# A change to a kernel

A Trainium2 kernel in raw Bass. Each change is traced through the code before it is run; then its result is given, and at the end why.

## The inputs

From the reference program:

~~~python
kernel_name = 'mk_xattn_ffn_d2_seqx_r4_22eaa5'
~~~

The reference program's inputs, by name, type and shape:

~~~text
x: float32 [4, 1024, 256]
ctx_1024: float32 [4, 77, 256]
mask_1x1xSxS2_fk1: float32 [1, 1, 1024, 77]
mask_Bx1xSxS2_bk1: bool [4, 1, 1024, 77]
L0_xattn_wq_w: float32 [256, 256]
L0_xattn_wq_b: float32 [256]
L0_xattn_wk_w: float32 [256, 256]
L0_xattn_wk_b: float32 [256]
L0_xattn_wv_w: float32 [256, 256]
L0_xattn_wv_b: float32 [256]
L0_xattn_wo_w: float32 [256, 256]
L0_xattn_wo_b: float32 [256]
L0_ffn_router: float32 [256, 8]
L0_ffn_experts_gate: float32 [8, 256, 128]
L0_ffn_experts_up: float32 [8, 256, 128]
L0_ffn_experts_down: float32 [8, 128, 256]
L0_ffn_shared_gate: float32 [256, 256]
L0_ffn_shared_up: float32 [256, 256]
L0_ffn_shared_down: float32 [256, 256]
L1_xattn_Wq: float32 [256, 256]
L1_xattn_bq: float32 [256]
L1_xattn_Wk: float32 [256, 256]
L1_xattn_bk: float32 [256]
L1_xattn_Wv: float32 [256, 256]
L1_xattn_bv: float32 [256]
L1_xattn_Wo: float32 [256, 256]
L1_xattn_bo: float32 [256]
L1_ffn_ln1_g: float32 [256]
L1_ffn_ln1_b: float32 [256]
L1_ffn_w1: float32 [1024, 256]
L1_ffn_b1: float32 [1024]
L1_ffn_ln2_g: float32 [1024]
L1_ffn_ln2_b: float32 [1024]
L1_ffn_w2: float32 [256, 1024]
L1_ffn_b2: float32 [256]
~~~

## The kernel

This version passes the check below. Parts that the changes do not touch are left out, as marked.

~~~python
from contextlib import ExitStack
import numpy as np
import concourse.bass as bass
from concourse import mybir
F32 = mybir.dt.float32
F32R = mybir.dt.float32r
BF16 = mybir.dt.bfloat16
U8 = mybir.dt.uint8
ALU = mybir.AluOpType
ACT = mybir.ActivationFunctionType
AX = mybir.AxisListType
P = 128
B, SQ, D = 4, 1024, 256
SK = 77
HEADS, DH = 16, 16
G = D // P
HG = HEADS // G
T = B * SQ // P
TB = SQ // P
CK = -(-HG * SK // P)
LASTK = HG * SK - (CK - 1) * P
QH = P // 4
NE, TOPK, DE, DS = 8, 2, 128, 256
CH = NE + DS // P
ST = 4
NG = T // ST
GW = ST * P
HID = 1024
KH = HID // P
MLP_ROWS = ("g1", "c1", "b1", "g2", "c2", "b2")
EPS = 1e-5
NEG = -1e9
HUGE = 3e38
MAGIC = 1.5 * 2.0 ** 23
SCORE = DH ** -0.5
def piece(t, width):
    return bass.ds(t * width, width)
def hold(dve, sem, value, spare):
    dve.wait_ge(sem, value)
    dve.memset(spare, 0.0)
def count(eng, sem, n):
    if n > 0:
        eng.wait_ge(sem, n)
def lay_out_steps(step, lead, lag=0):
    for t in range(-lead, T + lag):
        step(t, t % 2, lambda k: 0 <= t + k < T)
def run_steps(eng, step, lead, lag=0):
    first, last = lag, T - lead
    some = lambda t: lambda k: 0 <= t + k < T
    for t in range(-lead, first):
        step(t, t % 2, some(t))
    pairs = (last - first) // 2
    with eng.Fori(0, pairs) as i:
        for u in range(2):
            step(2 * i + (first + u), (first + u) % 2, lambda k: True)
    for t in range(first + 2 * pairs, T + lag):
        step(t, t % 2, some(t))
NORM_STEPS = 8
def norm_variance(dve, sb, r, s_r):
    dve.tensor_scalar(r[:, 0, :], sb["mv"][:, :, 1], EPS, None, ALU.add).then_inc(s_r, 1)
def norm_root(act, r, s_r, s_sd):
    act.wait_ge(s_r, 1)
    act.activation(r[:, 1, :], r[:, 0, :], ACT.Sqrt).then_inc(s_sd, 1)
# ... lines 64 to 76 left out
def load_phase(nc, dram, sb):
    with ExitStack() as ctx:
        s_c = ctx.enter_context(nc.semaphore("const_step"))
# ... lines 80 to 82 left out
        def _(sp):
            sp.dma_start(sb["ctx"][:], rows(dram["ctx"])).then_inc(sb["att_in"][0], 16)
            sp.dma_start(sb["aw"][0][:], rows(dram["aw"][0])).then_inc(sb["att_in"][0], 16)
            for b in range(B):
                sp.dma_start(sb["x"][:, b * TB:(b + 1) * TB, :],
                             dram["x"][b].rearrange("(t p) d -> p t d", p=P)).then_inc(sb["x_in"][b], 16)
            sp.dma_start(sb["gu"][:], rows(dram["gu"])).then_inc(sb["moe_in"], 16)
            sp.dma_start(sb["dn"][:], rows(dram["dn"])).then_inc(sb["moe_in"], 16)
            sp.dma_start(sb["rt"][:], rows(dram["rt"])).then_inc(sb["moe_in"], 16)
            sp.dma_start(sb["aw"][1][:], rows(dram["aw"][1])).then_inc(sb["att_in"][1], 16)
            sp.dma_start(sb["m1"][:], rows(dram["m1"])).then_inc(sb["att_in"][1], 16)
        @block.scalar
        def _(act):
            for n in range(2):
                done = sb["att_in"][n]
                act.dma_start(sb["bqkv"][n][:], dram["bqkv"][n].rearrange("p (a g) -> p a g", g=G)).then_inc(done, 16)
                act.dma_start(sb["bo"][n][:], dram["bo"][n].broadcast_to([P, D])).then_inc(done, 16)
                if n == 0:
                    act.dma_start(sb["m0"][:], rows(dram["m0"])).then_inc(done, 16)
# ... lines 102 to 122 left out
def norm_and_keys_phase(nc, dram, sb, layer):
    with ExitStack() as ctx:
        sem = lambda n: ctx.enter_context(nc.semaphore(n + str(layer) + sb["tag"]))
        sbt = lambda n, s, d=F32: ctx.enter_context(nc.sbuf_tensor(n + sb["tag"], s, d))
# ... lines 127 to 140 left out
        pst = lambda n, s: ctx.enter_context(nc.psum_tensor(n + sb["tag"], s, F32))
        pk = pst("pk", [P, G, 512])
        pv = pst("pv", [P, 2, 3 * 512])
        po = pk[:, G - 1, :]
        aw, bqkv, bo = sb["aw"][layer], sb["bqkv"][layer], sb["bo"][layer]
        arrived = lambda eng: eng.wait_ge(sb["att_in"][layer], 16 * (5 if layer == 0 else 4))
        block = ctx.enter_context(nc.Block())
        per_head = lambda ap: ap.rearrange("p (h k) -> p h k", k=SK)
        every_head = lambda ap: ap.rearrange("p (a k) -> p a k", a=1).broadcast_to([P, HG, SK])
        own_rows = sb["hmask"][:].rearrange("p (h a) -> p h a", a=1).broadcast_to([P, HG, SK])
        of_batch = lambda b, g: every_head(kt[:, g, b * SK:(b + 1) * SK])
        raw = lambda n: sb[("w1", "w2")[n]][:].rearrange("p k n -> p (k n)")
        rounded = lambda n: sb[("q1", "q2")[n]][:].rearrange("p k n -> p (k n)")
        @block.sync
        def _(sp):
            if layer == 1:
                for name in ("w1", "w2"):
                    sp.dma_start(sb[name][:], dram[name].rearrange("(k p) n -> p k n", p=P)).then_inc(sb["w_in"], 16)
                for name in MLP_ROWS:
                    sp.dma_start(sb[name][:], dram[name].broadcast_to(list(sb[name].shape))).then_inc(sb["mlp_in"], 16)
        @block.gpsimd
        def _(pool):
            if layer == 0:
                pairs = sb["kmask"][:].rearrange("p c (h a) -> p c h a", a=1).broadcast_to([P, CK, HG, DH])
                pool.tensor_copy(sb["sel"][:].rearrange("p c (h d) -> p c h d", d=DH), pairs)
            pool.wait_ge(s_kc, G)
            for b in range(B):
                pool.tensor_tensor(per_head(sb["K"][:, b * G + 1, :]), of_batch(b, 1), own_rows, ALU.mult)
        @block.scalar
        def _(act):
            if layer == 1:
                norm_root(act, r, s_r, s_sd)
            arrived(act)
            for b in range(B):
                if b >= 2:
                    act.wait_ge(s_v, b - 1)
                for k in range(G):
                    c = sb["ctx"][:, k, b * SK:(b + 1) * SK].rearrange("p (a n) -> p a n", a=1)
                    act.activation(rep[b % 2][:, k, 0:HG * SK].rearrange("p (a n) -> p a n", n=SK),
                                   c.broadcast_to([P, HG, SK]), ACT.Copy)
                    act.activation(rep[b % 2][:, k, HG * SK:CK * P], sb["ctx"][:, k, 0:CK * P - HG * SK],
                                   ACT.Copy).then_inc(s_rep, 1)
                if layer == 1 and b == 1:
                    act.wait_ge(sb["w_in"], 2 * 16)
                    for n in range(2):
                        act.activation(rounded(n), raw(n), ACT.Abs, accum_out=rows[:, n:n + 1]).then_inc(s_abs, 1)
            if layer == 0:
                norm_root(act, r, s_r, s_sd)
            else:
                for n in range(2):
                    act.wait_ge(s_abs, 2)
                    act.wait_ge(s_clip, n + 1)
                    act.activation(rounded(n), raw(n), ACT.Copy, bias=-MAGIC)
        @block.vector
        def _(dve):
            def keys():
                for g in range(G):
                    dve.wait_ge(s_kt, g + 1)
                    dve.tensor_scalar(kt[:, g, :], pk[:, g, 0:B * SK], bqkv[:, 1, g:g + 1], SCORE,
                                      ALU.add, ALU.mult).then_inc(s_kc, 1)
            def values(b):
                if b == 0:
                    dve.wait_ge(s_kc, 1)
                dve.tensor_tensor(per_head(sb["K"][:, b * G, :]), of_batch(b, 0), own_rows, ALU.mult)
                dve.wait_ge(s_v, b + 1)
                own_pairs = sb["kmask"][:].rearrange("p c (h a) -> p c h a", a=1).broadcast_to([P, CK, HG, DH])
                for g in range(G):
                    V = sb["V"][:, b * G + g, :, :]
                    v = pv[:, b % 2, 0:CK * D].rearrange("p (c w) -> p c w", w=D)[:, :, g * P:(g + 1) * P]
                    last = dve.tensor_tensor(V.rearrange("p c (h d) -> p c h d", d=DH),
                                             v.rearrange("p c (h d) -> p c h d", d=DH), own_pairs, ALU.mult)
                last.then_inc(s_vb, 1)
            def weights():
                dve.wait_ge(s_tot, 1)
                dve.tensor_scalar(sb["wsi"][:], po[:, 0:2], 1.0 / (HID * D), 1e-5, ALU.mult, ALU.max).then_inc(s_q, 1)
                dve.wait_ge(s_q, 1)
                dve.reciprocal(wsc[:], sb["wsi"][:]).then_inc(s_q, 1)
                dve.wait_ge(s_q, 2)
                for n in range(2):
                    dve.tensor_scalar(raw(n), raw(n), wsc[:, n:n + 1], 1.0, ALU.mult, ALU.min).then_inc(s_q, 1)
                for n in range(2):
                    dve.wait_ge(s_q, 3 + n)
                    dve.tensor_scalar(raw(n), raw(n), -1.0, MAGIC, ALU.max, ALU.add).then_inc(s_clip, 1)
            def stats(b):
                dve.wait_ge(sb["x_in"][b], 16)
                for t in range(b * TB, (b + 1) * TB):
                    last = dve.bn_stats(st[:, t, :], sb["x"][:, t, :])
                last.then_inc(s_bn, 1)
            if layer == 1:
                norm_variance(dve, sb, r, s_r)
            arrived(dve)
            for k in range(G):
                last = dve.tensor_scalar(bvb[:, k, :], sb["ones"][:], bqkv[:, 2, k:k + 1], None, ALU.mult)
            last.then_inc(s_bvb, 1)
            dve.wait_ge(s_bo, 1)
            dve.tensor_tensor(bo[:], bo[:], po[:, 0:D], ALU.add).then_inc(s_bo, 1)
            if layer == 0:
                dve.tensor_scalar(sb["mask"][:, 0:TB, :], sb["m0"][:], NEG, None, ALU.mult).then_inc(s_m, 1)
            else:
                dve.tensor_scalar(sb["mask"][:], sb["m1"][:], 0.0, None, ALU.is_equal).then_inc(s_m, 1)
                dve.wait_ge(s_m, 1)
                dve.tensor_scalar(sb["mask"][:], sb["mask"][:], HUGE, NEG, ALU.mult, ALU.add)
            keys()
            if layer == 1:
                norm_factors(dve, sb, r, s_r, s_sd)
            for b in range(B):
                if layer == 1 and b == B - 1:
                    weights()
                values(b)
                if layer == 0:
                    stats(b)
            if layer == 0:
                dve.wait_ge(s_bn, B)
                for t in range(T):
                    last = dve.bn_aggr(sb["mv"][:, t, :], st[:, t, :])
                last.then_inc(s_bn, 1)
                dve.wait_ge(s_bn, B + 1)
                norm_variance(dve, sb, r, s_r)
                norm_factors(dve, sb, r, s_r, s_sd)
        @block.tensor
        def _(pe):
            pe.wait_ge(s_bvb, 1)
            for k in range(G):
                mm = pe.matmul(po[:, 0:D], bvb[:, k, :], aw[:, k, 3 * D:4 * D], start=(k == 0), stop=(k == G - 1))
            mm.then_inc(s_bo, 1)
            for g in range(G):
                if g == G - 1:
                    pe.wait_ge(s_bo, 2)
                for k in range(G):
                    mm = pe.matmul(pk[:, g, 0:B * SK], aw[:, k, D + g * P:D + (g + 1) * P], sb["ctx"][:, k, :],
                                   start=(k == 0), stop=(k == G - 1))
                mm.then_inc(s_kt, 1)
            for b in range(B):
                if layer == 1 and b == B - 1:
                    pe.wait_ge(s_kc, G)
                    pe.wait_ge(s_abs, 2)
                    pe.matmul(po[:, 0:2], sb["ones"][:], rows[:], start=True, stop=True).then_inc(s_tot, 1)
                pe.wait_ge(s_rep, G * (b + 1))
                if b >= 2:
                    pe.wait_ge(s_vb, b - 1)
                for c in range(CK):
                    for k in range(G):
                        mm = pe.matmul(pv[:, b % 2, c * D:(c + 1) * D], rep[b % 2][:, k, c * P:(c + 1) * P],
                                       aw[:, k, 2 * D:3 * D], start=(k == 0), stop=(k == G - 1))
                mm.then_inc(s_v, 1)
def attention_phase(nc, sb, layer):
    tag = sb["tag"]
    with ExitStack() as ctx:
        sem = lambda n: ctx.enter_context(nc.semaphore(n + tag))
        sbt = lambda n, s, d=F32: ctx.enter_context(nc.sbuf_tensor(n + tag, s, d))
        pst = lambda n, s, d=F32: ctx.enter_context(nc.psum_tensor(n + tag, s, d))
        (padded, logged, refined, normed, xt_ps, xt_sb, q_ps, q_sb, scored, masked, maxed, shifted, exped, pt_ps, pt_sb,
         weighed, recips, o_norm, projected, biased, added, stated) = (sem(n) for n in (
             "padded", "logged", "refined", "normed", "xt_ps", "xt_sb", "q_ps", "q_sb", "scored", "masked", "maxed", "shifted",
             "exped", "pt_ps", "pt_sb", "weighed", "recips", "o_norm", "projected", "biased", "added", "stated"))
        NS = HG * SK
        HS = NS // 2
        chunks = [(g, c) for g in range(G) for c in range(CK)]
        J = -(-len(chunks) // 4)
        pair = lambda n, s: [sbt(f"{n}{i}", s) for i in range(2)]
        xn, xt, q, ot, rc = (pair(n, [P, D]) for n in ("xn", "xt", "q", "ot", "rc"))
        rf = sbt("rf", [P, D])
        sm = pair("sm", [P, G, NS])
        mx = pair("mx", [P, G, HG])
        pr = pair("pr", [P, G, CK * P])
        pt = pair("pt", [P, G * CK, P])
        st = pair("st", [P, 6])
        pA = pst("pA", [P, 512])
        pO = pst("pO", [P, 512])
        pS = pst("pS", [P, 4, 512])
        pT = pst("pT", [P, 2, 512])
        block = ctx.enter_context(nc.Block())
        aw, bqkv, bo = sb["aw"][layer], sb["bqkv"][layer], sb["bo"][layer]
        X, K, V, sel, MV = sb["x"], sb["K"], sb["V"], sb["sel"], sb["mv"]
        of_chunks = lambda j: range(4 * j, min(4 * j + 4, len(chunks)))
        meets = lambda c, h: max(c * P, h * 2 * SK) < min((c + 1) * P, (h + 1) * 2 * SK)
        rounds = [[(c, h) for h in range(4) for c in (h + r,) if c < CK and meets(c, h)] for r in range(2)]
        @block.gpsimd
        def _(pool):
            for u in range(2):
                pool.memset(pr[u][:, :, NS:CK * P], 0.0).then_inc(padded, 1)
            def shift(t, u, g):
                pool.wait_ge(maxed, G * t + g + 1)
                heads = sm[u][:, g, :].rearrange("p (h k) -> p h k", k=SK)
                pool.tensor_tensor(heads, heads,
                                   mx[u][:, g, :].rearrange("p (h a) -> p h a", a=1).broadcast_to([P, HG, SK]),
                                   ALU.subtract).then_inc(shifted, 1)
            def bias(t):
                pool.wait_ge(normed, t + 1)
                pool.tensor_tensor(X[:, t, :], X[:, t, :], bo[:], ALU.add).then_inc(biased, 1)
            def step(t, u, has):
                if has(1):
                    shift(t + 1, 1 - u, 0)
                    shift(t + 1, 1 - u, 1)
                    bias(t + 1)
            lay_out_steps(step, 3, 1)
        @block.tensor
        def _(pe):
            def turn_x(t, u):
                pe.wait_ge(normed, t + 1)
                count(pe, xt_sb, t)
                for k in range(G):
                    mm = pe.transpose(pA[:, k * P:(k + 1) * P], xn[u][:, k * P:(k + 1) * P], sb["ident"][:])
                mm.then_inc(xt_ps, 1)
            def queries(t, u):
                pe.wait_ge(xt_sb, t + 1)
                count(pe, q_sb, t)
                for g in range(G):
                    for k in range(G):
                        mm = pe.matmul(pA[:, D + g * P:D + (g + 1) * P], aw[:, k, g * P:(g + 1) * P],
                                       xt[u][:, k * P:(k + 1) * P], start=(k == 0), stop=(k == G - 1),
                                       skip_group_check=True)
                mm.then_inc(q_ps, 1)
            def scores(t, u):
                pe.wait_ge(q_sb, t + 1)
                for g in range(G):
                    count(pe, masked, G * (t - 1) + g + 1)
                    for half in range(2):
                        own = slice(half * (P // 2), (half + 1) * (P // 2))
                        mm = pe.matmul(pS[:, 2 * g + half, 0:HS], q[u][own, g * P:(g + 1) * P],
                                       K[own, (t // TB) * G + g, half * HS:(half + 1) * HS], start=True, stop=True)
                    mm.then_inc(scored, 1)
            def turn_p(t, u, j):
                if j == 0:
                    if t == 0:
                        pe.wait_ge(padded, 2)
                    pe.wait_ge(exped, G * t + 1)
                if j == 1:
                    pe.wait_ge(exped, G * t + 2)
                count(pe, pt_sb, J * t + j - 1)
                for n in of_chunks(j):
                    g, c = chunks[n]
                    mm = pe.transpose(pT[:, (J * t + j) % 2, (n % 4) * P:(n % 4 + 1) * P],
                                      pr[u][:, g, c * P:(c + 1) * P], sb["ident"][:])
                mm.then_inc(pt_ps, 1)
            def weigh(t, u):
                count(pe, added, t)
                for g in range(G):
                    pe.wait_ge(pt_sb, J * t + g + 2)
                    for r in range(2):
                        for what in range(2):
                            for c, h in rounds[r]:
                                own = slice(h * QH, (h + 1) * QH)
                                left = sel[:, c, own] if what else V[:, (t // TB) * G + g, c, own]
                                at = what * D + g * P
                                mm = pe.matmul(pO[own, at:at + P], left, pt[u][:, g * CK + c, :],
                                               start=(g == 0 and r == 0 and what == 0), stop=(r == 1),
                                               skip_group_check=True)
                mm.then_inc(weighed, 1)
            def project(t, u):
                pe.wait_ge(o_norm, t + 1)
                for k in range(G):
                    mm = pe.matmul(pO[:, 0:D], ot[u][:, k * P:(k + 1) * P], aw[:, k, 3 * D:4 * D],
                                   start=(k == 0), stop=(k == G - 1), skip_group_check=True)
                mm.then_inc(projected, 1)
            def step(t, u, has):
                if has(0):
                    turn_p(t, u, 0)
                    turn_p(t, u, 1)
                if has(2):
                    queries(t + 2, u)
                if has(0):
                    turn_p(t, u, 2)
                if has(-1):
                    project(t - 1, 1 - u)
                if has(2):
                    scores(t + 2, u)
                if has(3):
                    turn_x(t + 3, 1 - u)
                if has(0):
                    weigh(t, u)
            lay_out_steps(step, 4, 1)
        @block.scalar
        def _(act):
            def norm(t, u):
                count(act, xt_ps, t - 1)
                act.activation(xn[u][:], X[:, t, :], ACT.Identity, scale=sb["rs"][:, t:t + 1],
                               bias=sb["nm"][:, t:t + 1]).then_inc(normed, 1)
            def xt_out(t, u):
                act.wait_ge(xt_ps, t + 1)
                count(act, q_ps, t - 1)
                act.activation(xt[u][:], pA[:, 0:D], ACT.Copy).then_inc(xt_sb, 1)
            def exp(t, u, g):
                act.wait_ge(shifted, G * t + g + 1)
                if g == 0:
                    count(act, pt_ps, J * (t - 1))
                act.activation(pr[u][:, g, 0:NS], sm[u][:, g, :], ACT.Exp).then_inc(exped, 1)
            def pt_out(t, u, j):
                if j == 0:
                    count(act, weighed, t - 1)
                act.wait_ge(pt_ps, J * t + j + 1)
                lo, n = 4 * j, len(of_chunks(j))
                act.activation(pt[u][:, lo:lo + n, :].rearrange("p n t -> p (n t)"),
                               pT[:, (J * t + j) % 2, 0:n * P], ACT.Copy).then_inc(pt_sb, 1)
            def inverse(t, u):
                act.wait_ge(weighed, t + 1)
                act.activation(rc[u][:], pO[:, D:2 * D], ACT.Ln).then_inc(logged, 1)
                act.wait_ge(logged, t + 1)
                act.activation(rc[u][:], rc[u][:], ACT.Exp, scale=-1.0).then_inc(recips, 1)
            def step(t, u, has):
                if has(-1):
                    inverse(t - 1, 1 - u)
                if has(0):
                    pt_out(t, u, 0)
                    pt_out(t, u, 1)
                    pt_out(t, u, 2)
                if has(1):
                    exp(t + 1, 1 - u, 0)
                    exp(t + 1, 1 - u, 1)
                if has(3):
                    xt_out(t + 3, 1 - u)
                if has(4):
                    norm(t + 4, u)
            lay_out_steps(step, 4, 1)
        @block.vector
        def _(dve):
            def mask(t, u, g):
                dve.wait_ge(scored, G * t + g + 1)
                count(dve, exped, G * (t - 2) + g + 1)
                every = sb["mask"][:, t if layer else t % TB, :].rearrange("p (a b k) -> p a b k", a=1, b=1)
                dve.tensor_tensor(sm[u][:, g, :].rearrange("p (b h k) -> p b h k", b=2, k=SK),
                                  pS[:, 2 * g:2 * g + 2, 0:HS].rearrange("p b (h k) -> p b h k", k=SK),
                                  every.broadcast_to([P, 2, HG // 2, SK]),
                                  ALU.min if layer else ALU.add).then_inc(masked, 1)
            def largest(t, u, g):
                dve.wait_ge(masked, G * t + g + 1)
                dve.tensor_reduce(mx[u][:, g, :], sm[u][:, g, :].rearrange("p (h k) -> p h k", k=SK),
                                  AX.X, ALU.max).then_inc(maxed, 1)
            def q_out(t, u):
                dve.wait_ge(q_ps, t + 1)
                count(dve, scored, G * (t - 1))
                dve.tensor_tensor(q[u][:].rearrange("p (g n) -> p g n", g=G),
                                  pA[:, D:2 * D].rearrange("p (g n) -> p g n", g=G),
                                  bqkv[:, 0, :].rearrange("p (g a) -> p g a", a=1).broadcast_to([P, G, P]),
                                  ALU.add).then_inc(q_sb, 1)
            def refine(t, u):
                dve.wait_ge(recips, t + 1)
                dve.tensor_tensor(rf[:], pO[:, D:2 * D], rc[u][:], ALU.mult).then_inc(refined, 1)
                dve.wait_ge(refined, 2 * t + 1)
                dve.scalar_tensor_tensor(rc[u][:], rf[:], -2.0, rc[u][:], ALU.add, ALU.mult).then_inc(refined, 1)
            def normalise(t, u):
                count(dve, projected, t - 1)
                dve.wait_ge(refined, 2 * t + 2)
                dve.scalar_tensor_tensor(ot[u][:], pO[:, 0:D], -1.0, rc[u][:], ALU.mult, ALU.mult).then_inc(o_norm, 1)
            def add(t):
                dve.wait_ge(projected, t + 1)
                dve.wait_ge(biased, t + 1)
                dve.tensor_tensor(X[:, t, :], pO[:, 0:D], X[:, t, :], ALU.add).then_inc(added, 1)
            def stats(t, u):
                dve.wait_ge(added, t + 1)
                dve.bn_stats(st[u][:], X[:, t, :]).then_inc(stated, 1)
            def gather(t, u):
                dve.wait_ge(stated, t + 1)
                dve.bn_aggr(MV[:, t, :], st[u][:])
            def step(t, u, has):
                if has(1):
                    largest(t + 1, 1 - u, 0)
                    largest(t + 1, 1 - u, 1)
                if has(-1):
                    refine(t - 1, 1 - u)
                    normalise(t - 1, 1 - u)
                if has(2):
                    q_out(t + 2, u)
                if has(-1):
                    add(t - 1)
                if has(2):
                    mask(t + 2, u, 0)
                if has(-1):
                    stats(t - 1, 1 - u)
                if has(2):
                    mask(t + 2, u, 1)
                if has(-1):
                    gather(t - 1, 1 - u)
            lay_out_steps(step, 4, 1)
def moe_phase(nc, sb):
    tag = sb["tag"]
    with ExitStack() as ctx:
        sem = lambda n: ctx.enter_context(nc.semaphore(n + tag))
        sbt = lambda n, s, d=F32: ctx.enter_context(nc.sbuf_tensor(n + tag, s, d))
        pst = lambda n, s, d=F32: ctx.enter_context(nc.psum_tensor(n + tag, s, d))
        r, s_r, s_sd = sbt("r", [P, 3, T]), sem("rstd_step"), sem("sd")
        (rt_hi, gu_hi, dn_hi, gu_ready, dn_ready, normed, xt_ps, xh_ok, xt_ok, l_ps, l_sb, lt_ps, r_step, dist, exped, r_chain,
         gu_ps, silued, h_ok, hh_ok, hl_ok, dn_ps, added, stated) = (sem(n) for n in (
             "rt_hi", "gu_hi", "dn_hi", "gu_ready", "dn_ready", "normed", "xt_ps", "xh_ok", "xt_ok", "l_ps", "l_sb", "lt_ps", "r_step",
             "dist", "exped", "r_chain", "gu_ps", "silued", "h_ok", "hh_ok", "hl_ok", "dn_ps", "added",
             "stated"))
        NGU = CH * 2 * P
        wgh, wgl = sbt("wgh", [P, G, NGU], F32R), sbt("wgl", [P, G, NGU], F32R)
        wdh, wdl = sbt("wdh", [P, CH, D], F32R), sbt("wdl", [P, CH, D], F32R)
        wrh, wrl = sbt("wrh", [P, G, P], F32R), sbt("wrl", [P, G, P], F32R)
        xn = [sbt(f"xn{i}", [P, D]) for i in range(2)]
        xh, xl = sbt("xh", [P, 2 * G * GW], F32R), sbt("xl", [P, 2 * G * GW], F32R)
        lg = sbt("lg", [P, GW])
        lt = sbt("lt", [P, ST, NE])
        top = sbt("top", [P, ST])
        rank = sbt("rank", [P, ST, NE])
        gt, eq = sbt("gt", [P, ST, NE, NE]), sbt("eq", [P, ST, NE, NE])
        ds_ = sbt("ds", [P, ST, NE])
        ex = sbt("ex", [P, ST, NE])
        en = sbt("en", [P, ST, NE])
        sums = sbt("sums", [P, 2, ST])
        coef = sbt("coef", [P, 2 * ST * NE])
        sg = [sbt(f"sg{i}", [P, GW]) for i in range(2)]
        hf = [sbt(f"hf{i}", [P, GW]) for i in range(2)]
        hh = [sbt(f"hh{i}", [P, GW], F32R) for i in range(2)]
        hl = [sbt(f"hl{i}", [P, GW], F32R) for i in range(2)]
        st = sbt("st", [P, ST, 6])
        av = sbt("av", [P, ST, 2])
        spare = sbt("spare", [P, 1])
        pGU = [pst(f"pGU{i}", [P, 2, GW]) for i in range(2)]
        pD = pst("pD", [P, ST, D])
        pX = pst("pX", [P, 512])
        pL = pst("pL", [P, 512])
        block = ctx.enter_context(nc.Block())
        X = sb["x"][:].rearrange("p t d -> p (t d)")
        MV = sb["mv"][:].rearrange("p t a -> p (t a)")
        RS, NM = sb["rs"], sb["nm"]
        f32 = lambda ap: ap.bitcast(F32)
        TURNS, ROUTE = (1, 2, 3, 4), 6
        def part(j):
            return slice(j * (NGU // ST), (j + 1) * (NGU // ST))
        def xpart(buf, s, k, lo=0, n=GW):
            return buf[:, bass.ds((s % 2) * (G * GW) + (k * GW + lo), n)]
        @block.gpsimd
        def _(pool):
            def low(n, u):
                pool.wait_ge(hh_ok, n + 1)
                pool.wait_ge(dn_ps, n + 1)
                pool.tensor_tensor(hl[u][:], hf[u][:], f32(hh[u][:]), ALU.subtract).then_inc(hl_ok, 1)
            pool.sem_inc(hl_ok, 2)
            pool.wait_ge(dn_hi, 1)
            pool.tensor_tensor(wdl[:], sb["dn"][:], f32(wdh[:]), ALU.subtract).then_inc(dn_ready, 1)
            with pool.Fori(0, NG) as s:
                for c in range(CH):
                    low(s * CH + c, c % 2)
        @block.tensor
        def _(pe):
            pe.sem_inc(xt_ps, 2)
            pe.sem_inc(dn_ps, 2)
            def turn(s, j):
                t = ST * s + j
                pe.wait_ge(normed, t + 1)
                pe.wait_ge(xt_ok, t + 1)
                for k in range(G):
                    mm = pe.transpose(pX[:, k * P:(k + 1) * P], xn[j % 2][:, k * P:(k + 1) * P], sb["ident"][:])
                mm.then_inc(xt_ps, 1)
            def three(out, ah, al, bh, bl, first, last):
                pe.matmul(out, ah, bh, start=first, stop=False)
                pe.matmul(out, ah, bl, start=False, stop=False)
                return pe.matmul(out, al, bh, start=False, stop=last)
            def route(s):
                pe.wait_ge(xt_ok, ST * s + ST + 1)
                pe.wait_ge(r_step, s + 1)
                for k in range(G):
                    mm = three(pL[:], wrh[:, k, :], wrl[:, k, :], xpart(xh, s, k), xpart(xl, s, k),
                               k == 0, k == G - 1)
                mm.then_inc(l_ps, 1)
            def route_back(s):
                pe.wait_ge(l_sb, s + 1)
                for j in range(ST):
                    mm = pe.transpose(pL[:, j * P:(j + 1) * P], lg[:, j * P:(j + 1) * P], sb["ident"][:])
                mm.then_inc(lt_ps, 1)
            def gate_up(s, c):
                n = s * CH + c
                pe.wait_ge(xt_ok, ST * s + ST + 1)
                pe.wait_ge(h_ok, n + 1)
                for a in range(2):
                    at = (2 * c + a) * P
                    for k in range(G):
                        mm = three(pGU[c % 2][:, a, :], wgh[:, k, at:at + P], wgl[:, k, at:at + P],
                                   xpart(xh, s, k), xpart(xl, s, k), k == 0, k == G - 1)
                mm.then_inc(gu_ps, 1)
            def down(s, c):
                n = s * CH + c
                pe.wait_ge(hl_ok, n + 3)
                if c != CH - 1:
                    pe.wait_ge(added, s * (CH - 1) + c + 1)
                for j in range(ST):
                    first = c != CH - 1 and j % 2 == 0
                    h, l = hh[c % 2][:, j * P:(j + 1) * P], hl[c % 2][:, j * P:(j + 1) * P]
                    pe.matmul(pD[:, j, :], h, wdh[:, c, :], start=first, stop=False, skip_group_check=True)
                    pe.matmul(pD[:, j, :], h, wdl[:, c, :], start=False, stop=False, skip_group_check=True)
                    mm = pe.matmul(pD[:, j, :], l, wdh[:, c, :], start=False, stop=(c != CH - 2),
                                   skip_group_check=True)
                mm.then_inc(dn_ps, 1)
            for j in range(ST):
                turn(0, j)
            route(0)
            pe.wait_ge(gu_ready, ST)
            gate_up(0, 0)
            route_back(0)
            pe.wait_ge(dn_ready, 1)
            with pe.Fori(0, NG - 1) as s:
                for c in range(CH):
                    if c in TURNS:
                        turn(s + 1, TURNS.index(c))
                    if c == ROUTE:
                        route(s + 1)
                    if c == ROUTE + 1:
                        route_back(s + 1)
                    if c < CH - 1:
                        gate_up(s, c + 1)
                    else:
                        gate_up(s + 1, 0)
                    down(s, c)
            for c in range(CH):
                if c < CH - 1:
                    gate_up(NG - 1, c + 1)
                down(NG - 1, c)
        @block.scalar
        def _(act):
            norm_root(act, r, s_r, s_sd)
            act.wait_ge(sb["moe_in"], 48)
            act.activation(wdh[:], sb["dn"][:], ACT.Copy).then_inc(dn_hi, 1)
            def weights_high(j):
                act.activation(wgh[:, :, part(j)], sb["gu"][:, :, part(j)], ACT.Copy).then_inc(gu_hi, 1)
            def x_high(s, j):
                act.wait_ge(xt_ps, ST * s + j + 3)
                for k in range(G):
                    last = act.activation(xpart(xh, s, k, j * P, P), pX[:, k * P:(k + 1) * P], ACT.Copy)
                last.then_inc(xh_ok, 1)
            def logits_out(s):
                act.wait_ge(l_ps, s + 1)
                act.activation(lg[:], pL[:], ACT.Copy).then_inc(l_sb, 1)
            def soft(s):
                act.wait_ge(dist, s + 1)
                act.activation(ex[:], ds_[:], ACT.Silu)
                act.activation(en[:], ds_[:], ACT.Silu, scale=-1.0).then_inc(exped, 1)
            def silu(n, u):
                act.wait_ge(gu_ps, n + 1)
                act.activation(sg[u][:], pGU[u][:, 0, :], ACT.Silu).then_inc(silued, 1)
            def high(n, u):
                act.wait_ge(h_ok, n + 3)
                act.wait_ge(dn_ps, n + 1)
                act.activation(hh[u][:], hf[u][:], ACT.Copy).then_inc(hh_ok, 1)
            for j in range(ST):
                weights_high(j)
                x_high(0, j)
            logits_out(0)
            silu(0, 0)
            soft(0)
            with act.Fori(0, NG - 1) as s:
                for c in range(CH):
                    high(s * CH + c, c % 2)
                    if c in TURNS:
                        x_high(s + 1, TURNS.index(c))
                    if c == ROUTE:
                        logits_out(s + 1)
                    silu(s * CH + c + 1, (c + 1) % 2)
                    if c == ROUTE + 2:
                        soft(s + 1)
            for c in range(CH):
                high((NG - 1) * CH + c, c % 2)
                if c < CH - 1:
                    silu((NG - 1) * CH + c + 1, (c + 1) % 2)
        @block.vector
        def _(dve):
            dve.sem_inc(xt_ok, 1)
            dve.sem_inc(r_step, 1)
            dve.sem_inc(h_ok, 2)
            dve.sem_inc(added, 1)
            norm_variance(dve, sb, r, s_r)
            norm_factors(dve, sb, r, s_r, s_sd)
            dve.wait_ge(sb["moe_in"], 48)
# ... lines 705 to 709 left out
            def weights_low(j):
                dve.wait_ge(gu_hi, j + 1)
                dve.tensor_tensor(wgl[:, :, part(j)], sb["gu"][:, :, part(j)], f32(wgh[:, :, part(j)]),
                                  ALU.subtract).then_inc(gu_ready, 1)
            def norm(s, j):
                t = ST * s + j
                dve.wait_ge(xt_ps, t + 1)
                dve.tensor_scalar(xn[j % 2][:], X[:, piece(t, D)], RS[:, bass.ds(t, 1)],
                                  NM[:, bass.ds(t, 1)], ALU.mult, ALU.add).then_inc(normed, 1)
            def x_low(s, j):
                dve.wait_ge(xh_ok, ST * s + j + 1)
                for k in range(G):
                    last = dve.tensor_tensor(xpart(xl, s, k, j * P, P), pX[:, k * P:(k + 1) * P],
                                             f32(xpart(xh, s, k, j * P, P)), ALU.subtract)
                last.then_inc(xt_ok, 1)
            R = 12
# ... lines 726 to 738 left out
            def route_b(s):
                dve.wait_ge(r_chain, s * R + 3)
                dve.tensor_tensor(eq[:], eq[:], sb["lower"][:].rearrange("p (a i) j -> p a (i j)", a=1)
                                  .broadcast_to([P, ST, NE * NE]).rearrange("p a (i j) -> p a i j", j=NE),
                                  ALU.mult).then_inc(r_chain, 1)
                dve.wait_ge(r_chain, s * R + 4)
                dve.tensor_tensor(gt[:], gt[:], eq[:], ALU.add).then_inc(r_chain, 1)
# ... lines 746 to 761 left out
            def product(n, u):
                dve.wait_ge(silued, n + 1)
                dve.wait_ge(hl_ok, n + 1)
                dve.tensor_tensor(hf[u][:], pGU[u][:, 1, :], sg[u][:], ALU.mult).then_inc(h_ok, 1)
            def add(s, c):
                dve.wait_ge(dn_ps, s * CH + c + 3)
                dve.wait_ge(r_chain, (s + 1) * R)
                dve.wait_ge(added, s * (CH - 1) + (c if c < NE else NE) + 1)
                for j in range(ST):
                    xs = X[:, bass.ds((s * ST + j) * D, D)]
                    if c < NE:
                        last = dve.scalar_tensor_tensor(
                            xs, pD[:, j, :], coef[:, bass.ds((s % 2) * (ST * NE) + (j * NE + c), 1)], xs,
                            ALU.mult, ALU.add)
                    else:
                        last = dve.tensor_tensor(xs, pD[:, j, :], xs, ALU.add)
                last.then_inc(added, 1)
            def stats(s):
                hold(dve, added, (s + 1) * (CH - 1) + 1, spare[:])
                for j in range(ST):
                    last = dve.bn_stats(st[:, j, :], X[:, bass.ds((s * ST + j) * D, D)])
                last.then_inc(stated, 1)
            def moments(s):
                hold(dve, stated, 2 * s + 1, spare[:])
                for j in range(ST):
                    last = dve.bn_aggr(av[:, j, :], st[:, j, :])
                last.then_inc(stated, 1)
                dve.wait_ge(stated, 2 * s + 2)
                dve.tensor_copy(MV[:, bass.ds(s * (2 * ST), 2 * ST)], av[:].rearrange("p j a -> p (j a)"))
# ... lines 791 to 833 left out
def mlp_phase(nc, dram, sb):
    with ExitStack() as ctx:
        sem = lambda n: ctx.enter_context(nc.semaphore(n + "_m"))
        sbt = lambda n, s, d=F32: ctx.enter_context(nc.sbuf_tensor(n + "_m", s, d))
        pst = lambda n, s, d=F32: ctx.enter_context(nc.psum_tensor(n + "_m", s, d))
# ... lines 839 to 862 left out
        X = sb["x"][:].rearrange("p t d -> p (t d)")
        out = dram["out"].rearrange("b s d -> (b s) d")
        LEAD, LAG = 6, 1
# ... lines 866 to 868 left out
        def _(sp):
            for t in range(T):
                sp.wait_ge(y_ok, t + 1)
                sp.dma_start(out[t * P:(t + 1) * P, :], tile(t)).then_inc(stored, 16)
            sp.wait_ge(stored, 16 * T)
# ... lines 874 to 879 left out
            def x_affine(t, u):
                if t >= 2:
                    pool.wait_ge(qat_ps, t - 1)
                pool.tensor_scalar(ha[u][:], tile(t), sb["rs"][:, t:t + 1], sb["nm"][:, t:t + 1],
                                   ALU.mult, ALU.add).then_inc(x_step, 1)
                pool.wait_ge(x_step, 3 * t + 1)
                pool.tensor_tensor(ha[u][:], ha[u][:], sb["g1"][:], ALU.mult).then_inc(x_step, 1)
                pool.tensor_tensor(tile(t), tile(t), sb["b2"][:], ALU.add).then_inc(biased, 1)
                pool.wait_ge(x_step, 3 * t + 2)
                pool.tensor_tensor(ha[u][:], ha[u][:], sb["c1"][:], ALU.add).then_inc(x_step, 1)
            def diagonal(t, u):
                pool.wait_ge(xs_ok, 3 * t + 3)
                if t >= 2:
                    pool.wait_ge(up_ps, t - 1)
                pool.tensor_scalar(dg[u][:], sb["ident"][:], col(sa[u], 4), 1.0, ALU.mult, ALU.mult).then_inc(diag_ok, 1)
            def root(t, u):
                pool.wait_ge(var_ok, t + 1)
                pool.tensor_tensor(col(se[u], 4), col(se[u], 3), half[:], ALU.pow).then_inc(rooted, 1)
            def step(t, u, has):
                if has(6):
                    x_affine(t + 6, u)
                if has(5):
                    diagonal(t + 5, 1 - u)
                if has(3):
                    root(t + 3, 1 - u)
            lay_out_steps(step, LEAD, LAG)
        @block.tensor
        def _(pe):
            def turn_x(t, u):
                pe.wait_ge(qx_ok, t + 1)
                if t >= 1:
                    pe.wait_ge(qat_sb, t)
                for k in range(G):
                    mm = pe.transpose(pA[:, k * P:(k + 1) * P], ha[u][:, k * P:(k + 1) * P], sb["ident"][:])
                mm.then_inc(qat_ps, 1)
            def offset(t, u):
                pe.wait_ge(diag_ok, t + 1)
                if t >= 2:
                    pe.wait_ge(gelu_ok, t - 1)
                for n in range(2):
                    half_row = slice(n * 512, (n + 1) * 512)
                    pe.matmul(pU[u][:, half_row], dg[u][:], sb["b1"][:, half_row], start=True, stop=False)
            def up(t, u):
                pe.wait_ge(qat_sb, t + 1)
                for n in range(2):
                    half_row = slice(n * 512, (n + 1) * 512)
                    for k in range(G):
                        mm = pe.matmul(pU[u][:, half_row], qat[u][:, k, :], sb["q1"][:, k, half_row],
                                       start=False, stop=(k == G - 1))
                mm.then_inc(up_ps, 1)
            def turn_h(t, u):
                pe.wait_ge(qh_ok, t + 1)
                if t >= 1:
                    pe.wait_ge(qct_sb, t)
                for k in range(KH):
                    mm = pe.transpose(pC[:, k * P:(k + 1) * P], hn[u][:, k * P:(k + 1) * P], sb["ident"][:])
                mm.then_inc(qct_ps, 1)
            def down(t, u):
                pe.wait_ge(qct_sb, t + 1)
                if t >= 1:
                    pe.wait_ge(y_ok, t)
                for k in range(KH):
                    mm = pe.matmul(pY[:, 0:D], qct[u][:, k, :], sb["q2"][:, k, :], start=(k == 0), stop=(k == KH - 1))
                mm.then_inc(down_ps, 1)
            def step(t, u, has):
                if has(4):
                    turn_x(t + 4, u)
                    offset(t + 4, u)
                if has(1):
                    turn_h(t + 1, 1 - u)
                if has(4):
                    up(t + 4, u)
                if has(1):
                    down(t + 1, 1 - u)
# ... lines 954 to 957 left out
            def x_turned(t, u):
                act.wait_ge(qat_ps, t + 1)
                if t >= 2:
                    act.wait_ge(up_ps, t - 1)
                act.activation(qat[u][:].rearrange("p k n -> p (k n)"), pA[:, 0:D], ACT.Copy,
                               bias=-MAGIC).then_inc(qat_sb, 1)
            def h_rounded(t, u):
                act.wait_ge(hs_ok, 2 * t + 1)
                act.activation(hn[u][:], hn[u][:], ACT.Copy, bias=MAGIC, scale=col(sc[u], 2)).then_inc(qh_ok, 1)
            def squares(t, u):
                act.wait_ge(mean_ok, t + 1)
                if t >= 1:
                    act.wait_ge(squared, t)
                act.activation(sq[:], ge[u][:], ACT.Square, bias=col(se[u], 1),
                               accum_out=col(se[u], 2)).then_inc(squared, 1)
            def h_turned(t, u):
                act.wait_ge(qct_ps, t + 1)
                if t >= 2:
                    act.wait_ge(down_ps, t - 1)
                act.activation(qct[u][:].rearrange("p k n -> p (k n)"), pC[:], ACT.Copy, bias=-MAGIC).then_inc(qct_sb, 1)
            def gelu(t, u):
                act.wait_ge(up_ps, t + 1)
                if t >= 2:
                    act.wait_ge(squared, t - 1)
                    act.wait_ge(centred, t - 1)
                act.activation(ge[u][:], pU[u][:], ACT.Gelu, scale=col(sa[u], 3),
                               accum_out=col(se[u], 0)).then_inc(gelu_ok, 1)
            def step(t, u, has):
                if has(4):
                    x_turned(t + 4, u)
                if has(1):
                    h_rounded(t + 1, 1 - u)
                if has(3):
                    squares(t + 3, 1 - u)
                if has(1):
                    h_turned(t + 1, 1 - u)
                if has(4):
                    gelu(t + 4, u)
# ... lines 996 to 1001 left out
            def mean(t, u):
                dve.wait_ge(gelu_ok, t + 1)
                dve.tensor_scalar(col(se[u], 1), col(se[u], 0), -1.0 / HID, None, ALU.mult).then_inc(mean_ok, 1)
            def centre(t, u):
                dve.wait_ge(mean_ok, t + 1)
                if t >= 2:
                    dve.wait_ge(qct_ps, t - 1)
                dve.scalar_tensor_tensor(hn[u][:], ge[u][:], col(se[u], 1), sb["g2"][:],
                                         ALU.add, ALU.mult).then_inc(centred, 1)
            def variance(t, u):
                dve.wait_ge(squared, t + 1)
                dve.tensor_scalar(col(se[u], 3), col(se[u], 2), 1.0 / HID, EPS, ALU.mult, ALU.add).then_inc(var_ok, 1)
            def scale(t, u):
                dve.wait_ge(rooted, t + 1)
                dve.wait_ge(centred, t + 1)
                dve.scalar_tensor_tensor(hn[u][:], hn[u][:], col(se[u], 4), sb["c2"][:],
                                         ALU.mult, ALU.add).then_inc(affine, 1)
            def largest_h(t, u):
                dve.wait_ge(affine, t + 1)
                dve.tensor_reduce(col(sc[u], 0), hn[u][:], AX.X, ALU.max, apply_absolute_value=True).then_inc(hmax_ok, 1)
            def largest_x(t, u):
                dve.wait_ge(x_step, 3 * t + 3)
                dve.tensor_reduce(col(sa[u], 0), ha[u][:], AX.X, ALU.max, apply_absolute_value=True).then_inc(xmax_ok, 1)
            def unit_h(t, u):
                dve.wait_ge(hmax_ok, t + 1)
                dve.tensor_scalar(col(sc[u], 1), col(sc[u], 0), 1e-5, 1.0 / 127.0, ALU.max, ALU.mult).then_inc(hs1_ok, 1)
            def unit_x(t, u):
                dve.wait_ge(xmax_ok, t + 1)
                dve.tensor_scalar(col(sa[u], 1), col(sa[u], 0), 1e-5, 1.0 / 127.0, ALU.max, ALU.mult).then_inc(xs1_ok, 1)
            def factors_h(t, u):
                dve.wait_ge(hs1_ok, t + 1)
                dve.reciprocal(col(sc[u], 2), col(sc[u], 1)).then_inc(hs_ok, 1)
                dve.tensor_scalar(col(sc[u], 3), col(sc[u], 1), sb["wsi"][:, 1:2], None, ALU.mult).then_inc(hs_ok, 1)
            def factors_x(t, u):
                dve.wait_ge(xs1_ok, t + 1)
                dve.reciprocal(col(sa[u], 2), col(sa[u], 1)).then_inc(xs_ok, 1)
                dve.tensor_scalar(col(sa[u], 3), col(sa[u], 1), sb["wsi"][:, 0:1], None, ALU.mult).then_inc(xs_ok, 1)
            def round_x(t, u):
                dve.wait_ge(xs_ok, 3 * t + 1)
                dve.tensor_scalar(ha[u][:], ha[u][:], col(sa[u], 2), MAGIC, ALU.mult, ALU.add).then_inc(qx_ok, 1)
            def inverse_x(t, u):
                dve.wait_ge(xs_ok, 3 * t + 2)
                dve.reciprocal(col(sa[u], 4), col(sa[u], 3)).then_inc(xs_ok, 1)
            def result(t, u):
                dve.wait_ge(down_ps, t + 1)
                dve.wait_ge(biased, t + 1)
                dve.wait_ge(hs_ok, 2 * t + 2)
                dve.scalar_tensor_tensor(tile(t), pY[:, 0:D], col(sc[u], 3), tile(t), ALU.mult, ALU.add).then_inc(y_ok, 1)
            def step(t, u, has):
                if has(3):
                    mean(t + 3, 1 - u)
                if has(2):
                    scale(t + 2, u)
                if has(0):
                    result(t, u)
                if has(5):
                    largest_x(t + 5, 1 - u)
                if has(2):
                    largest_h(t + 2, u)
                if has(5):
                    unit_x(t + 5, 1 - u)
                if has(2):
                    unit_h(t + 2, u)
                if has(5):
                    factors_x(t + 5, 1 - u)
                if has(2):
                    factors_h(t + 2, u)
                if has(5):
                    inverse_x(t + 5, 1 - u)
                    round_x(t + 5, 1 - u)
                if has(3):
                    centre(t + 3, 1 - u)
                    variance(t + 3, 1 - u)
            lay_out_steps(step, LEAD, LAG)
def build(nc, dram):
    with ExitStack() as ctx:
        sb = {}
        def keep(name, shape, dt=F32):
            sb[name] = ctx.enter_context(nc.sbuf_tensor(name, shape, dt))
# ... lines 1081 to 1093 left out
        for name in ("moe_in", "mlp_in", "w_in"):
            sb[name] = ctx.enter_context(nc.semaphore(name))
        sb["x_in"] = [ctx.enter_context(nc.semaphore(f"x_in{b}")) for b in range(B)]
        sb["att_in"] = [ctx.enter_context(nc.semaphore(f"att_in{n}")) for n in range(2)]
        for name in ("aw", "bqkv", "bo"):
            sb[name] = [None, None]
        def attention_weights(stack, layer):
            for name, shape in (("aw", [P, G, 4 * D]), ("bqkv", [P, 3, G]), ("bo", [P, D])):
                sb[name][layer] = stack.enter_context(nc.sbuf_tensor(f"{name}{layer}", shape, F32))
        def attention(layer):
            with ExitStack() as att:
                sb["tag"] = f"_a{layer}"
                sb["K"] = att.enter_context(nc.sbuf_tensor(f"K{layer}", [P, B * G, HG * SK], F32))
                sb["V"] = att.enter_context(nc.sbuf_tensor(f"V{layer}", [P, B * G, CK, P], F32))
                sb["mask"] = att.enter_context(nc.sbuf_tensor(f"mask{layer}", [P, T if layer else TB, SK], F32))
                if layer == 0:
                    load_phase(nc, dram, sb)
                with ExitStack() as raw:
                    if layer == 1:
                        sb["w1"] = raw.enter_context(nc.sbuf_tensor("w1", [P, G, HID], F32))
                        sb["w2"] = raw.enter_context(nc.sbuf_tensor("w2", [P, KH, D], F32))
# ... lines 1115 to 1118 left out
        for name, shape in (("gu", [P, G, CH * 2 * P]), ("dn", [P, CH, D]), ("rt", [P, G, NE])):
            sb[name] = moe.enter_context(nc.sbuf_tensor(name, shape, F32))
        with ExitStack() as first:
            attention_weights(first, 0)
            sb["m0"] = first.enter_context(nc.sbuf_tensor("m0", [P, TB, SK], F32))
# ... lines 1124 to 1133 left out
def kernel(**inputs):
# ... lines 1135 to 1160 left out
    for name, v in keep.items():
        arrays[name + "_in"] = np.ascontiguousarray(v)
        dram[name] = nc.dram_tensor(name + "_in", v.shape, mybir.dt.from_np(v.dtype), kind="ExternalInput").ap()
    dram["out"] = nc.dram_tensor("out_x", (B, SQ, D), F32, kind="ExternalOutput").ap()
# ... lines 1165 to 1169 left out
~~~

## The check

Each version is built for the chip and then run in the instruction-level simulator with its race detector on. The run must end, and the outputs must be finite and agree with the reference within bounds. A version can fail by a data race, a semaphore race, a deadlock, NaN or inf, wrong values, a read of memory that it has not written, or a refusal by the build. The simulator fills memory that was never written with NaN and refuses most reads of bytes that still belong to an earlier tile. The race detector takes semaphore waits and drains, with what follows from them, as order. Queue order serves between TensorE's matmuls and transposes, except in the row-tile case below; on another engine it does not order a compute instruction's write after an earlier compute instruction's read, whatever the distance. It also counts as data races, when nothing orders them, two engines on one PSUM bank and 32-partition quadrant, reads included; two matmuls from different row tiles of one tiling mode into one bank and quadrant; and two Pool instructions in which different Q7 cores both read or both write the same 16 partitions, the cores being counted from each operand's start partition. A wait on an engine's compute instruction covers its earlier compute instructions. Most reads of SBUF or PSUM bytes last written under another tensor's name are refused, padding included.

## Change 1, to the kernel above

~~~diff
--- before.py
+++ after.py
@@ -403,10 +403,10 @@
                     turn_p(t, u, 2)
                 if has(-1):
                     project(t - 1, 1 - u)
+                if has(3):
+                    turn_x(t + 3, 1 - u)
                 if has(2):
                     scores(t + 2, u)
-                if has(3):
-                    turn_x(t + 3, 1 - u)
                 if has(0):
                     weigh(t, u)
             lay_out_steps(step, 4, 1)
@@ -446,9 +446,10 @@
                     pt_out(t, u, 2)
                 if has(1):
                     exp(t + 1, 1 - u, 0)
-                    exp(t + 1, 1 - u, 1)
                 if has(3):
                     xt_out(t + 3, 1 - u)
+                if has(1):
+                    exp(t + 1, 1 - u, 1)
                 if has(4):
                     norm(t + 4, u)
             lay_out_steps(step, 4, 1)
@@ -495,12 +496,13 @@
             def step(t, u, has):
                 if has(1):
                     largest(t + 1, 1 - u, 0)
-                    largest(t + 1, 1 - u, 1)
                 if has(-1):
                     refine(t - 1, 1 - u)
                     normalise(t - 1, 1 - u)
                 if has(2):
                     q_out(t + 2, u)
+                if has(1):
+                    largest(t + 1, 1 - u, 1)
                 if has(-1):
                     add(t - 1)
                 if has(2):
~~~

### Trace

1. The hunks.
   - PE step: `turn_x(t + 3, 1 - u)` moves ahead of `scores(t + 2, u)`. It touches `pA` columns 0:256, `xn`, and semaphores `normed`, `xt_sb`, `xt_ps`.
   - ACT step: `exp(t + 1, 1 - u, 1)` moves behind `xt_out(t + 3, 1 - u)`. It touches `sm`, `pr`, `exped`, with `pA` 0:256, `xt`, `xt_sb` as the neighbour.
   - DVE step: `largest(t + 1, 1 - u, 1)` moves behind `refine`, `normalise` and `q_out(t + 2, u)`. It touches `sm`, `mx`, `maxed`.

2. Hunk 1, the layout. `pA = pst("pA", [P, 512])` is 512 fp32 = 2048 bytes per partition, one bank. Columns 0:256 hold the transposed x and 256:512 the queries. The bank has three users: PE (`turn_x`, `queries`), ACT (`xt_out`) and DVE (`q_out`, which reads `pA[:, D:2 * D]`).

3. Before the change, PE at step t ran `queries(t+2)`, then `scores(t+2)` with `pe.wait_ge(q_sb, t + 1)` taken at t+2, so q_sb >= t+3, then `turn_x(t+3)`. The query read of the bank, `q_out(t+2)`, ends with `.then_inc(q_sb, 1)`, bringing q_sb to t+3. The bank was therefore free when `turn_x(t+3)` wrote.

4. Does another wait now cover that read? First trips by hand.
   - PE t=-3: `turn_x(0)`. It needs normed >= 1, raised by ACT t=-4.
   - ACT t=-3: `xt_out(0)` raises xt_sb to 1, then `norm(1)` raises normed to 2 (its count on xt_ps is 0).
   - PE t=-2: `queries(0)` waits xt_sb >= 1, writes `pA` 256:512, and raises q_ps to 1. `project` is absent. `turn_x(1)` waits normed >= 2 and `count(pe, xt_sb, 1)`, both already met. It writes `pA` 0:256 at once.
   - DVE t=-2: `q_out(0)` waits q_ps >= 1 and reads `pA` 256:512.
   
   After q_ps reaches 1, the DVE read and the PE transposes are both ready. `scores(0)` with its q_sb >= 1 comes only after them.

5. A middle trip, t=5. `queries(7)` raises q_ps to 8. Next come `turn_p(5,·,2)` and `project(4)`, then `turn_x(8)`. The `turn_p` wait is on pt_sb = 3*5+2-1 = 16. `project(4)` waits o_norm >= 5, raised by `normalise(4)`, which precedes `q_out(7)` on DVE and says nothing of its completion. `turn_x(8)` waits normed >= 9 (ACT step 4) and xt_sb >= 8 (ACT step 4). None follows from q_sb = 8. The last such pair is `turn_x(31)` against `q_out(30)` at t=28, with the same gap.

6. Do disjoint columns save it? The Trainium skill's page "PSUM — Partial Sum Buffer" says two different engines on the same bank and 32-partition quadrant collide, even at disjoint columns, and a colliding reader mostly gets wrong data. Both accesses span all 128 partitions of this one bank, so the check counts the pair as a data race.

7. A second pair comes with it. `xt_out(t+3)` waits xt_ps >= t+4, raised by the early `turn_x(t+3)`, plus `count(act, q_ps, ...)` at t+2. Neither covers `q_out(t+2)`. ACT and DVE may thus read the `pA` bank together, which also counts.

8. Hunk 2: can the ACT order close a cycle? `xt_out(t+3)` needs PE `turn_x(t+3)`, which sits behind `project(t-1)`. That needs DVE `normalise(t-1)`, which needs `recips` from `inverse(t-1)` at the head of the same ACT step. DVE ahead of it has only `largest(t+1,0)`, whose `masked` came in the previous step. No leg needs `exp(t+1,1)`. The `exped` numbering 2(t+1)+1, 2(t+1)+2 keeps its order.

9. Hunk 3: `largest(t+1,1)` now sits behind `q_out(t+2)`, which needs `queries(t+2)` on PE. That waits behind `turn_p(t,·,1)` for exped >= 2t+2, from `exp(t,1)` in ACT step t-1, fed by `largest(t,1)` of DVE step t-1. Each dependence goes to an earlier step, so the chain ends. `maxed` still rises g=0 then g=1. `mask(t+2,u,·)` writes `sm[u]` while the moved reduction reads `sm[1-u]`, so they do not overlap.

10. Values: the transposes of `turn_x(t+3)` clear written bits of the bank, but the two query groups in it are already complete, and the next ones begin with `start=(k == 0)`. No value fault follows by itself.

11. Forecast: no deadlock is met, and the run should reach t=-2 of layer 0, where PE's `turn_x(1)` and DVE's `q_out(0)` use the `pA` bank with no order between them. The lost q_sb wait ahead of `turn_x` is the first and certain fault, a PSUM bank data race.

Verdict before the run: it fails with a data race (chance of passing: 3 in 100).

### Result

The version failed with a data race.

~~~text
PsumBankConflict: PSUM bank conflict (core 0): DVE READ(pA_a0) and the earlier PE WRITE(pA_a0) both use PSUM bank 0, partitions 0-31, and nothing orders them: the earlier instruction is PE instruction #54 and engine DVE is only synchronized with PE instructions through #52.
Prior Instruction I-532 :  PE Matmult out=[dt.float32@pA_a0_set+128:[[512, 128], [1, 128]]] in=[dt.float32@ident_set:[[128, 128], [1, 128]], dt.float32@xn1_a0_set+128:[[256, 128], [1, 128]]] start_tensor_calc=True stop_tensor_calc=True is_transpose=True tile_size=(128, 128) tile_position=(0, 0)  update:S[xt_ps_a0]++1
Current Instruction I-3424 : DVE TensorTensor wait:S[q_ps_a0]>=1 out=[dt.float32@q0_a0_set:[[256, 128], [1, 256]]] in=[dt.float32@pA_a0_set+256:[[512, 128], [1, 256]], dt.float32@bqkv0_set:[[6, 128], [1, 2], [0, 128]]] op=AluOpType.add  update:S[q_sb_a0]++1
~~~

## Trying a fix

Steps 4 and 6 found it: DVE I-3424 is `q_out(0)`, whose q_ps wait covers PE only through #52, the end of `queries(0)`; PE #54, I-532, is `turn_x(1)`'s second transpose. `turn_x(t)` must wait for q_sb >= t, which also cures step 7's pair. All eight PSUM banks are taken.

~~~diff
--- before.py
+++ after.py
@@ -340,4 +340,5 @@
                 pe.wait_ge(normed, t + 1)
                 count(pe, xt_sb, t)
+                count(pe, q_sb, t)
                 for k in range(G):
                     mm = pe.transpose(pA[:, k * P:(k + 1) * P], xn[u][:, k * P:(k + 1) * P], sb["ident"][:])
~~~

Bank use becomes a chain: `turn_x`, `xt_out`, `queries`, `q_out`, then the next `turn_x`, each behind a wait. The count t is what `q_out(t - 1)` raises, and t=0 skips it. The new risk is a cycle, but that `q_out` needs only `queries` already issued, the previous step's `scores`, and a `normalise` that `project` already awaited. The moved `exp` and `largest` keep their own waits; a fault hidden there remains a small risk. Chance of passing: 94 in 100.

The patched version passed the check.

The run confirms that the wait closes the reported conflict, with no cycle or second fault shown; the patched version was not run on a chip. The patch cures the fault: the transposes stay ahead of `scores`, giving up only their unordered overlap with the previous `q_out`, which one bank does not allow. The moved `exp` and `largest` passed with it, and no run tested either alone. One point of the try needs care: the `scored` count in `q_out` itself reaches back to the `scores` of two steps before, and the previous step's `scores` enters through the `mask` calls ahead of it in the DVE queue, among other ways; both are issued before the new wait, so no cycle follows.

## Why change 1 failed

The deciding rule, in the check and in the Trainium skill's page "PSUM — Partial Sum Buffer", is that two engines may not use one bank and quadrant unordered, even at disjoint columns. Before the change, the `q_sb` wait in `scores(t + 2, u)` protected the bank only because it stood ahead of `turn_x(t + 3, 1 - u)`. On a chip an overlap in time raises `PSUM_COLLISION` and mostly gives the reader wrong data, so harm is possible (not run).

The trace in hindsight. The forecast was right, and steps 4 and 6 decided it, on the pair the message names. One detail of step 4 is not assured by the code: "both already met". `queries(0)` establishes only `xt_sb` >= 1; `norm(1)` is issued after `xt_out(0)`, so `normed` >= 2 may still be pending. The race stands, since neither wait covers `q_out(0)`. The numbers of step 5 recount correctly, but its sentence "None follows from q_sb = 8" states the implication backwards: `xt_sb` >= 8 does follow from `q_sb` = 8, because `q_out(7)` needs `queries(7)`, which waits for it. What the race needs is that none of these waits implies `q_sb` = 8, and that holds. The ACT and DVE pair of step 7 is real in the failing code, though no message shows it. The patched version lacks it, because `xt_out` waits on `xt_ps`, which now follows `q_sb`. The patched version keeps the reorderings that steps 8 and 9 cleared of deadlock, and its pass supports them in the simulator. In step 9, "Each dependence goes to an earlier step" is false as written: `q_out(t+2)` needs `queries(t+2)` of the same step, and the chain it follows reaches the step before only at `exp(t,1)`; it still ends.

To carry over. When an access to PSUM is moved ahead of another stage, list the waits that stage supplied, and check every other engine that reads or writes any column of the same PSUM bank and quadrant.
